# A change to a kernel

A Trainium2 kernel in raw Bass. Each change is traced through the code before it is run; then its result is given, and at the end why.

## The inputs

The reference program's inputs, by name, type and shape:

~~~text
L0_attn_x: float32 [4, 1024, 128]
L0_attn_time_decay: float32 [1, 1, 128]
L0_attn_time_first: float32 [1, 1, 128]
L0_attn_time_mix_k: float32 [1, 1, 128]
L0_attn_time_mix_v: float32 [1, 1, 128]
L0_attn_time_mix_r: float32 [1, 1, 128]
L0_attn_Wk: float32 [128, 128]
L0_attn_Wv: float32 [128, 128]
L0_attn_Wr: float32 [128, 128]
L0_attn_Wo: float32 [128, 128]
L0_ffn_w_gate: int32 [384, 128]
L0_ffn_w_up: int32 [384, 128]
L0_ffn_w_down: int32 [128, 384]
L1_attn_Wq: float32 [128, 128]
L1_attn_bq: float32 [128]
L1_attn_Wk: float32 [128, 128]
L1_attn_bk: float32 [128]
L1_attn_Wv: float32 [128, 128]
L1_attn_bv: float32 [128]
L1_attn_Wo: float32 [128, 128]
L1_attn_bo: float32 [128]
L1_ffn_ln_gamma: float32 [128]
L1_ffn_ln_beta: float32 [128]
L1_ffn_abel_w: float32 [128, 128]
L1_ffn_abel_b: float32 [128]
L1_ffn_moe_gate_w: float32 [128, 8]
L1_ffn_moe_gate_b: float32 [8]
L1_ffn_ew1: float32 [8, 128, 256]
L1_ffn_eb1: float32 [8, 256]
L1_ffn_ew2: float32 [8, 256, 128]
L1_ffn_eb2: float32 [8, 128]
L1_ffn_gens: float32 [3, 128, 128]
L1_ffn_gc_w: float32 [256, 1]
L1_ffn_gc_b: float32 [1]
~~~

## The kernel

This version passes the check below. Parts that the changes do not touch are left out, as marked.

~~~python
from contextlib import ExitStack
import concourse.bass as bass
from concourse import mybir
ALU = mybir.AluOpType
ACT = mybir.ActivationFunctionType
F32 = mybir.dt.float32
F16 = mybir.dt.float16
BF16 = mybir.dt.bfloat16
I32 = mybir.dt.int32
U32 = mybir.dt.uint32
AX = mybir.AxisListType
RMAX = bass.bass_isa.ReduceOp.max
# ... lines 13 to 27 left out
    before = [v for v in range(u) if MM1_BANK[v] == MM1_BANK[u]]
# ... lines 29 to 31 left out
def after(eng, sem, count):
    if isinstance(count, int) and count <= 0:
        return
    eng.wait_ge(sem, count)
# ... lines 36 to 45 left out
    def link(self, instruction, wait=None):
# ... lines 47 to 102 left out
def macaron_kernel(nc, ins, out):
# ... lines 104 to 108 left out
    E, _, EH = ins["L1_ffn_ew1"].shape
# ... lines 110 to 114 left out
    with ctx:
# ... lines 116 to 120 left out
        psum = ctx.enter_context(nc.psum_tensor("bank", [P, 8 * CH], F32))
        bank = [psum[:, i * CH:(i + 1) * CH] for i in range(8)]
# ... lines 123 to 183 left out
        arena = sb("arena", [P, 34600])
# ... lines 185 to 194 left out
        tm = Buffers()
        tm.XN = a.take([1 + 2 * CH])
        tm.PM = a.take([1 + 2 * CH])
        tm.SA = a.take([1 + 2 * CH])
        tm.SB = a.take([1 + 2 * CH])
        tm.d = a.take([2, CH])
        tm.rl = a.take([4, CH])
        tm.ex = a.take([8, CH])
        tm.f2v = a.take([CH])
        tm.e2v = a.take([CH])
        tm.n1 = a.take([CH])
        tm.n2 = a.take([CH])
        tm.num = a.take([CH])
        tm.ns = a.take([CH])
        tm.den = a.take([CH])
        tm.lnd = a.take([CH])
        tm.r0 = a.take([CH])
        tm.t = a.take([CH])
        tm.y0 = a.take([CH])
        tm.sr = a.take([2, CH])
        tm.y = a.take([2, CH])
# ... lines 216 to 237 left out
        mo = Buffers()
        mo.xn = a.take([CH])
        mo.xhi = a.take([2, CH], F16)
        mo.xlo = a.take([2, CH], F16)
        mo.wB = a.take([2, E, CH])
        mo.hw = a.take([4, CH])
        mo.hhi = a.take([8, CH], F16)
        mo.hlo = a.take([8, CH], F16)
        mo.ab = a.take([2, CH])
        mo.dm = a.take([CH])
        mo.r = a.take([CH])
        mo.lgs = a.take([TILES, E])
        mo.top = a.take([TILES, E])
        mo.topi = a.take([TILES, E], U32)
        mo.topf = a.take([TILES, E])
        mo.dtop = a.take([TILES])
        mo.th = a.take([TILES])
        mo.eq = a.take([2, TILES, E])
        mo.sum = a.take([TILES, E])
        mo.diff = a.take([TILES, E])
        mo.wd = a.take([TILES, E])
# ... lines 259 to 286 left out
        mo.wT = a.take([2, CH])
# ... lines 288 to 359 left out
        TM.ex = sem("mix_ex")
# ... lines 361 to 368 left out
        TM.e2v = sem("mix_e2v")
        TM.num = sem("mix_num")
# ... lines 371 to 383 left out
        MO.wpT = sem("moe_wpT")
        MO.wT = sem("moe_wT")
# ... lines 386 to 389 left out
        MO.wd = sem("moe_wd")
# ... lines 391 to 491 left out
        def _(sp):
# ... lines 493 to 531 left out
            def routes(c):
                sp.wait_ge(MO.wT, c + 1)
                for k in range(E // 2):
                    after(sp, MO.wB[k], 16 * c)
                sp.dma_start(wrows[c % 2], mo.wT[0:E, c % 2, :]).then_inc(MO.wd, 16)
                sp.wait_ge(MO.wd, 16 * (c + 1))
# ... lines 538 to 555 left out
        def _(pool):
# ... lines 557 to 592 left out
            def bias_parts():
# ... lines 594 to 598 left out
                for k in range(3):
# ... lines 600 to 602 left out
                    if k < 2:
                        chain.link(pool.tensor_tensor(sm.bias_left[:, k, :], left, sm.bias_part[:, k, :],
                                                      ALU.subtract))
# ... lines 606 to 635 left out
            def low_fold(blocks):
                for g in blocks:
                    pool.wait_ge(S0.fhi, g + 1)
                    pool.tensor_tensor(ew2lo[:, TILES * g:TILES * g + TILES, :].rearrange("p a b -> p (a b)"),
                                       sm.blkT[:, g, :],
                                       ew2hi[:, TILES * g:TILES * g + TILES, :].rearrange("p a b -> p (a b)"),
                                       ALU.subtract).then_inc(S0.flo, 1)
            def ahead(S, first, number):
# ... lines 644 to 648 left out
                if number == 3:
                    pool.wait_ge(S0.small2, 1)
                    pool.memset(mo.wT, 0.0)
            def ffn0(S, first, number):
                def step(i, p, lead, mid, lag):
                    if mid:
                        for j in range(HB if lead else HB - 1):
                            u = HB * p + j
                            pool.wait_ge(S.hhi, HB * i + j + 1)
                            pool.tensor_tensor(f0.hlo[:, u, :], f0.h[:, u % 2, :], f0.hhi[:, u, :],
                                               ALU.subtract).then_inc(S.hlo, 1)
                        if number == 3 and not lag:
# ... lines 661 to 664 left out
            def mixing(S, first, number):
                pool.wait_ge(S.init, 1)
                def step(i, p, far, lead, mid, lag):
                    o = p * CH
                    if mid:
# ... lines 670 to 677 left out
                        pool.tensor_tensor(tm.num, tm.n1, tm.e2v, ALU.add).then_inc(S.num, 1)
                        pool.wait_ge(S.num, 3 * i + 1)
                        pool.wait_ge(S.sr, i + 1)
                        pool.tensor_tensor(tm.ns, tm.num, tm.sr[:, p, :], ALU.mult).then_inc(S.num, 1)
                        pool.wait_ge(S.num, 3 * i + 2)
                        pool.wait_ge(S.dex, 2 * i + 2)
                        pool.tensor_tensor(tm.y0, tm.ns, tm.r0, ALU.mult).then_inc(S.num, 1)
                deep_pipeline(pool, first, NCH, step)
            def experts(S, first, number):
                def step(i, p, lead, mid, lag):
                    def low(u):
                        pool.wait_ge(S.hhi, NU * i + u + 1)
                        pool.tensor_tensor(mo.hlo[:, u % 8, :], mo.hw[:, u % 4, :], mo.hhi[:, u % 8, :],
                                           ALU.subtract).then_inc(S.hlo, 1)
# ... lines 692 to 736 left out
        def _(act):
# ... lines 738 to 773 left out
                        A(sm.R, bank[FOLD.m][:, 0:P], ACT.Copy).then_inc(S0.mt, 1)
            def fold_b():
                for g in range(NU // TILES):
                    act.wait_ge(S0.fm, g + 1)
                    A(ew2hi[:, TILES * g:TILES * g + TILES, :].rearrange("p a b -> p (a b)"),
                      bank[FOLD.out[g % 2]][:, :], ACT.Copy, scale=WS)
                    A(sm.blkT[:, g, :], bank[FOLD.out[g % 2]][:, :], ACT.Copy, scale=WS).then_inc(S0.fhi, 1)
                act.wait_ge(S0.fm, NU // TILES + 1)
                act.wait_ge(S0.consts, N_CONST)
                A(ebw[0:E, :], bank[FOLD.small][0:E, P:2 * P], ACT.Copy, scale=WS).then_inc(S0.fhi, 1)
            def normalise(c, zp, sem, first, number, tiles=range(TILES)):
                scale, bias = (rr, nbias2) if number in (4, 6) else (rstd, nbias)
                if tiles[0] == 0 and isinstance(c, int) and c < first + 3:
                    parts = (3, 4, 4) if number == 5 else (1, 2, 4)
                    act.wait_ge(LN.rstd, 4 * (number - 1) + parts[c - first])
                for t in tiles:
                    tile = tile_of(c - first, t, number)
                    last = A(Z[:, zp, t * P:(t + 1) * P], X[:, bass.ds(tile * P, P)], ACT.Identity,
                             bias=bias[:, bass.ds(tile, 1)], scale=scale[:, bass.ds(tile, 1)])
                if tiles[-1] == TILES - 1:
                    last.then_inc(sem, 1)
            def ahead(S, first, number):
                if number > 1:
                    normalise(first, 0, S.z, first, number)
            def ffn0(S, first, number):
                def step(i, p, lead, mid, lag):
                    def low(j):
                        act.wait_ge(S.h, HB * i + j + 1)
                        A(f0.hhi[:, HB * p + j, :], f0.h[:, (HB * p + j) % 2, :], ACT.Copy).then_inc(S.hhi, 1)
                    for j in range(HB):
                        if lead and mid and j == HB - 1:
                            act.wait_ge(S.tr, i + 2)
                            A(f0.xhi[:, 1 - p, :], bank[0][:, :], ACT.Copy).then_inc(S.xhi, 1)
                        if mid and not lead and j > 1:
                            low(j - 1)
                        if mid:
                            act.wait_ge(S.gu, HB * i + j + 1)
                            A(f0.sg[:, (HB * p + j) % 2, :], bank[1 + (HB * p + j) % 2][:, :], ACT.Silu,
                              scale=QSCALE).then_inc(S.sg, 1)
                        if lead and mid and j == 0:
                            normalise(i + 1, 1 - p, S.z, first, number)
                        if mid and j and (lead or j == 1):
                            low(j - 1)
                        if lag and j == 1:
                            act.wait_ge(S.down_mm, i)
                            A(f0.y, bank[5][:, :], ACT.Copy).then_inc(S.y, 1)
                        if lead and not mid and j == HB - 1:
                            act.wait_ge(S.tr, i + 2)
                            A(f0.xhi[:, 1 - p, :], bank[0][:, :], ACT.Copy).then_inc(S.xhi, 1)
                    if mid:
                        low(HB - 1)
                    if mid and not lag:
                        act.wait_ge(LN.rstd, 4 * number)
                pipeline(act, first, NCH, step, led=number == 1)
            def mixing(S, first, number):
                def step(i, p, far, lead, mid, lag):
                    n = 1 - p
                    def decays(m):
                        act.wait_ge(S.d, 2 * (i + 1) + m + 1)
                        for k, sign in enumerate((-1.0, 1.0) if m == 0 else (1.0, -1.0)):
                            A(tm.rl[:, 2 * m + k, :], tm.d[:, m, :], ACT.Relu, scale=sign).then_inc(S.rl, 1)
                        act.wait_ge(S.rl, 4 * (i + 1) + 2 * m + 2)
                        if m:
                            after(act, S.n12, 2 * i)
                        A(tm.ex[:, 4 * n + 2 * m:4 * n + 2 * m + 2, :], tm.rl[:, 2 * m:2 * m + 2, :], ACT.Exp,
                          scale=-1.0).then_inc(S.ex, 1)
                    if far and lead:
                        normalise(i + 2, p, S.z, first, number)
                    if lead:
                        act.preload_act_table_set("natural_log_exp_and_others")
                        decays(0)
                    if far:
                        act.wait_ge(S.tr, i + 3)
                        after(act, S.kv, 3 * (i + 2))
                        o = 1 + p * CH
                        A(tm.XN[:, o:o + CH], bank[0][:, :], ACT.Copy).then_inc(S.xn, 1)
# ... lines 850 to 855 stand in the diff
                        A(tm.lnd, tm.den, ACT.Ln).then_inc(S.dex, 1)
                        act.wait_ge(S.dex, 2 * i + 1)
                        A(tm.r0, tm.lnd, ACT.Exp, scale=-1.0).then_inc(S.dex, 1)
                    if mid and not lead:
                        fold_b()
                    if lead:
                        if lag:
                            act.wait_ge(S.num, 3 * i - 1)
                        act.wait_ge(S.kv, 3 * (i + 1) + 2)
                        A(tm.sr[:, n, :], bank[3 + 3 * n][:, :], ACT.Sigmoid).then_inc(S.sr, 1)
                deep_pipeline(act, first, NCH, step)
            def experts(S, first, number):
                def step(i, p, lead, mid, lag, onward):
                    def high(c, u):
                        act.wait_ge(S.hw, NU * c + u + 1)
                        after(act, S.mm2, NU * c + u - 7)
                        A(mo.hhi[:, u % 8, :], mo.hw[:, u % 4, :], ACT.Copy).then_inc(S.hhi, 1)
                    def copies(i):
                        act.wait_ge(S.tr, i + 2)
                        A(mo.xn, bank[6][:, :], ACT.Copy).then_inc(S.xn, 1)
                        A(mo.xhi[:, 1 - p, :], bank[6][:, :], ACT.Copy).then_inc(S.xhi, 1)
                    for u in range(NU):
                        if mid:
                            act.wait_ge(S.mm1, NU * i + u + 1)
                            A(bank[MM1_BANK[u]][:, :], bank[MM1_BANK[u]][:, :], ACT.Gelu, scale=1.0 / WS,
                              bias=eb1[:, u:u + 1]).then_inc(S.gelu, 1)
                            if u == 1 and not lag:
                                copies(i)
                            if u:
                                high(i, u - 1)
                        if lead and u == 2 and (lag or not mid):
                            copies(i)
                        if onward and u in (10, 11, 12, 15):
                            normalise(i + 2, p, S.z, first, number, [(10, 11, 12, 15).index(u)])
                        if lag and u == 9:
                            act.wait_ge(S.gate, i)
                            A(bank[6][:, :], bank[6][:, :], ACT.Tanh, scale=0.5, bias=gcbh[:, :]).then_inc(S.tg, 1)
                        if lead and u == 6:
                            act.wait_ge(S.dtop, i + 2)
                            A(mo.th, mo.dtop, ACT.Tanh, scale=0.5).then_inc(S.th, 1)
                        if mid and u == 13:
                            act.wait_ge(S.abel_mm, i + 1)
                            A(mo.ab[:, p, :], bank[7][:, :], ACT.Gelu, scale=1.0 / WS, bias=abel_b[:, :])\
                                .then_inc(S.abel, 1)
                    if mid:
                        high(i, NU - 1)
                    if mid and not lag:
                        act.wait_ge(LN.rstd, 4 * number)
                onward_pipeline(act, first, NCH, step)
            def flow(S, first, number):
                def turned_output(c):
                    act.wait_ge(S.oTp, c + 1)
                    after(act, S.out, c)
                    A(fl.oT, bank[4], ACT.Copy).then_inc(S.oT, 1)
                for i in range(-1, NCH + 1):
                    a, b, c = i + 1, i, i - 1
                    now = 0 <= b < NCH
                    if 1 <= c:
                        turned_output(c - 1)
                    if a < NCH:
                        act.wait_ge(S.tr, a + 1)
                        after(act, S.vp, a)
                        A(fl.xT, bank[1], ACT.Copy).then_inc(S.xT, 1)
                    if now:
                        act.wait_ge(S.pr2, b + 1)
                        A(fl.cum2, psum[:, 3 * CH:5 * CH], ACT.Copy).then_inc(S.snap2, 1)
                        act.preload_act_table_set("natural_log_exp_and_others")
                        act.wait_ge(S.con, b + 1)
                        A(fl.cs, fl.con[:, TILES * HEADS:2 * TILES * HEADS], ACT.Exp, scale=place_inv[:, b:b + 1])\
                            .then_inc(S.cs, 1)
                    if a < NCH:
                        act.wait_ge(S.qkp, a + 1)
                        after(act, S.qq, a - 1)
                        qk = fl.qk[:, a % 2, :].rearrange("p (s b c) -> p b s c", s=2, c=P)
                        for m in range(2):
                            A(qk[:, 2 * m:2 * m + 2, :, :], bank[1 + m].rearrange("p (b s c) -> p b s c", b=2, c=P),
# ... lines 932 to 957 left out
        def _(dve):
            TS, TT, STT = dve.tensor_scalar, dve.tensor_tensor, dve.scalar_tensor_tensor
            flat = "p a b -> p (a b)"
            halves = "p (a b) -> p a b"
            def setup():
# ... lines 963 to 966 left out
                STT(out=sm.rr[:, :, 0:P], in0=sm.G, scalar=1.0 / TAYLOR, in1=sm.ident3, op0=ALU.mult, op1=ALU.add)\
# ... lines 968 to 972 left out
                def low(k):
                    dve.wait_ge(S0.f0hi, k + 1)
                    TT(f0lo[:, k, :], bank[k][:, 0:HB * P], f0hi[:, k, :], ALU.subtract).then_inc(S0.f0lo, 1)
                for n, k in enumerate(range(TAYLOR - 1, 0, -1)):
                    for r in range(NROT):
                        dve.wait_ge(S0.hp, NROT * n + r + 1)
                        if k > 1:
                            STT(out=sm.rr[:, r, 0:P], in0=bank[5 + r][:, 0:P], scalar=1.0 / k,
# ... lines 981 to 993 left out
                for i in range(SQUARINGS):
                    for r in range(NROT):
                        dve.wait_ge(S0.loop_pe, NROT * i + r + 1)
                        STT(out=sm.rr[:, r, :], in0=sm.rr[:, r, :], scalar=2.0, in1=bank[5 + r][:, 0:2 * P],
# ... lines 998 to 1009 left out
                TT(f0.xlo[:, 0, :], bank[0][:, :], f0.xhi[:, 0, :], ALU.subtract).then_inc(FF.xlo, 1)
# ... lines 1011 to 1019 left out
                STT(out=ew1lo[:, :, :], in0=sm.ew1, scalar=gamma_s[:, 0:1], in1=ew1hi[:, :, :], op0=ALU.mult,
                    op1=ALU.subtract)
                STT(out=ablo[:, :], in0=sm.ab, scalar=gamma_s[:, 0:1], in1=abhi[:, :], op0=ALU.mult,
                    op1=ALU.subtract)
# ... lines 1024 to 1037 left out
                    last = dve.bn_stats(stats[:, bass.ds(tile, 1), :], X[:, bass.ds(tile * P, P)])
                last.then_inc(LN.bn, 1)
            norm_chain = Chain(dve, LN.dve)
            def variances(number, last):
                chunks = slice(NCH - 1, NCH) if last else slice(1 if number == 1 else 0, NCH - 1)
                dve.wait_ge(LN.bn, NCH * number - 1 - (not last))
                variance_of(chunks, number if number == 6 else 0, LN.var)
            def variance_of(chunks, number, sem):
                part = lambda whole: chunk_cols(whole, chunks, number)
                col = lambda k: part(stats[:, :, k:k + 1].rearrange("p t o -> p (t o)"))
                nm, m, v = part(nmean[:, :]), part(halfd[:, :]), part(var[:, :])
                link = norm_chain.link
                TT(m, col(1), col(4), ALU.subtract).then_inc(LN.dve, 1)
                TT(v, col(2), col(5), ALU.add).then_inc(LN.dve, 1)
                norm_chain.n += 2
                link(STT(out=nm, in0=col(1), scalar=-1.0, in1=col(4), op0=ALU.mult, op1=ALU.subtract))
                TS(nm, nm, 0.5, None, ALU.mult).then_inc(LN.dve, 1)
                norm_chain.n += 1
                link(STT(out=m, in0=m, scalar=0.25, in1=m, op0=ALU.mult, op1=ALU.mult))
                STT(out=v, in0=v, scalar=1.0 / P, in1=m, op0=ALU.mult, op1=ALU.add).then_inc(sem, 1)
            def ahead(S, first, number):
                if number > 1:
                    variances(number, True)
            def add_to_x(c, first, in0, scalar, sem, number=0):
                xc = X[:, bass.ds((c - first) * CH, CH)]
                if number in STRIDED:
                    xc = X4[:, :, bass.ds(c - first, 1), :]
                    in0 = in0.rearrange("p (b n c) -> p b n c", b=TILES, n=1)
                STT(out=xc, in0=in0, scalar=scalar, in1=xc, op0=ALU.mult, op1=ALU.add).then_inc(sem, 1)
            def finish_x(c, first, in0, scalar, sem, count):
                add_to_x(c, first, in0, scalar, sem)
                wait_apart(dve, sem, count)
                tile_stats(c - first)
            def ffn0(S, first, number):
                if first == 0:
                    dve.memset(spare[:, 1:2], 0.0).then_inc(S.x, CREDIT)
                def step(i, p, lead, mid, lag):
                    if lag and not mid:
                        variances(number + 1, False)
                    if mid:
                        for j in range(HB):
                            if lead and j == HB - 1:
                                dve.wait_ge(S.xhi, i + 2)
                                TT(f0.xlo[:, 1 - p, :], bank[0][:, :], f0.xhi[:, 1 - p, :], ALU.subtract)\
                                    .then_inc(S.xlo, 1)
                            u = (HB * p + j) % 2
                            dve.wait_ge(S.sg, HB * i + j + 1)
                            after(dve, S.hlo, HB * i + j - 1)
                            STT(out=f0.h[:, u, :], in0=bank[3 + u][:, :], scalar=QSCALE, in1=f0.sg[:, u, :],
                                op0=ALU.mult, op1=ALU.mult).then_inc(S.h, 1)
                    if mid and not lag and number == FOLD.stage:
                        fold_a()
                    if lead and not mid:
                        dve.wait_ge(S.xhi, i + 2)
                        TT(f0.xlo[:, 1 - p, :], bank[0][:, :], f0.xhi[:, 1 - p, :], ALU.subtract)\
                            .then_inc(S.xlo, 1)
                    if lag:
                        dve.wait_ge(S.down, i)
                        add_to_x(i - 1, first, bank[7][:, :], 0.5 * QSCALE, S.x)
                        if mid and not lead:
                            u = HB * p + HB - 1
                            dve.wait_ge(S.hhi, HB * i + HB)
                            dve.wait_ge(S.hlo, HB * i + HB - 1)
                            TT(f0.hlo[:, u, :], f0.h[:, u % 2, :], f0.hhi[:, u, :], ALU.subtract).then_inc(S.hlo, 1)
                        wait_apart(dve, S.x, i + CREDIT)
                        tile_stats(i - 1 - first)
                pipeline(dve, first, NCH, step, led=number == 1)
            def mixing(S, first, number):
                w, u = wneg[:, 0:1], tvec[:, 1:2]
                dve.memset(tm.XN[:, 0:1], 0.0)
                dve.memset(tm.PM[:, 0:1], FAR)
                dve.memset(tm.SA[:, 0:1], 0.0)
                dve.memset(tm.SB[:, 0:1], 0.0).then_inc(S.init, 1)
                dve.wait_ge(S.init, 1)
                dve.memset(spare[:, 1:2], 0.0).then_inc(S.x, CREDIT)
                def step(i, p, far, lead, mid, lag):
# ... lines 1114 to 1119 stand in the diff
                        dve.wait_ge(S.kv, 3 * (i + 1) + 1)
                        dve.tensor_tensor_scan(tm.PM[:, now], w.to_broadcast([P, CH]), k,
                                               tm.PM[:, c:c + 1] if n else FAR, ALU.add, ALU.max).then_inc(S.pm, 1)
                        dve.wait_ge(S.pm, i + 2)
                        after(dve, S.rl, 4 * (i + 1))
                        STT(out=tm.d[:, 0, :], in0=tm.PM[:, before], scalar=w, in1=k, op0=ALU.add,
                            op1=ALU.subtract).then_inc(S.d, 1)
                        STT(out=tm.d[:, 1, :], in0=k, scalar=u, in1=tm.PM[:, before], op0=ALU.add,
                            op1=ALU.subtract).then_inc(S.d, 1)
                    if lag:
# ... lines 1130 to 1139 stand in the diff
                        dve.wait_ge(S.kv, 3 * i + 3)
                        dve.wait_ge(S.ex, 2 * i + 1)
                        TT(tm.f2v, f2, v, ALU.mult).then_inc(S.f2v, 1)
# ... lines 1143 to 1152 stand in the diff
                        dve.wait_ge(S.out, i)
                        finish_x(i - 1, first, bank[7][:, :], -1.0, S.x, i + CREDIT)
                deep_pipeline(dve, first, NCH, step)
            def experts(S, first, number):
                own = Chain(dve, S.own, 9)
                if first == 0:
                    dve.memset(spare[:, 1:2], 0.0).then_inc(S.x, CREDIT)
                ZADD = (8, 11, 12, 14)
                def step(i, p, lead, mid, lag):
                    if lag and not mid and number < 6:
                        variances(number + 1, False)
                    n = 1 - p
                    for u in range(NU):
                        if lag and u == 3:
                            dve.wait_ge(S.mm2, NU * i)
                            dve.wait_ge(S.abel, i)
                            STT(out=mo.dm, in0=bank[5][:, :], scalar=0.5 / WS, in1=mo.ab[:, n, :],
                                op0=ALU.mult, op1=ALU.subtract).then_inc(S.dm, 1)
                        if mid:
                            dve.wait_ge(S.gelu, NU * i + u + 1)
                            if u % (2 * EB) == 0:
                                dve.wait_ge(S.wB[u // (2 * EB)], 16 * i + 16)
                            after(dve, S.hlo, NU * i + u - 3)
                            TT(mo.hw[:, u % 4, :], bank[MM1_BANK[u]][:, :], mo.wB[:, p, u // EB, :], ALU.mult)\
                                .then_inc(S.hw, 1)
                        if lead and u == 3:
                            dve.wait_ge(S.xhi, i + 2)
                            TT(mo.xlo[:, n, :], bank[6][:, :], mo.xhi[:, n, :], ALU.subtract).then_inc(S.xlo, 1)
                        if lead and u in ZADD:
                            if u == ZADD[0]:
                                dve.wait_ge(S.z, i + 2)
                                if isinstance(i, int) and i < first + 1:
                                    dve.wait_ge(LN.rstd, 4 * number - (3 if i + 1 == first else 0))
                            k = tile_of(i + 1 - first, ZADD.index(u), number)
                            tile, c = X[:, bass.ds(k * P, P)], bass.ds(k, 1)
# ... lines 1188 to 1193 stand in the diff
                                op1=ALU.mult).then_inc(S.m, 1)
                            dve.wait_ge(S.m, i)
                            STT(out=mo.r, in0=bank[6][:, :], scalar=0.5, in1=mo.ab[:, n, :], op0=ALU.mult,
                                op1=ALU.add).then_inc(S.r, 1)
                        if lead and u == 4:
                            own.at(i + 1)
                            dve.wait_ge(S.logits, i + 2)
                            own.link(TT(mo.lgs, bank[7][:, 0:TILES * E].rearrange("p (t e) -> p t e", e=E),
                                        gate_b4[:, :, :], ALU.add), wait_apart)
                            for t in range(TILES):
                                last = dve.max(mo.top[:, t, :], mo.lgs[:, t, :])
                            own.link(last)
                            TT(mo.dtop.rearrange("p (t o) -> p t o", o=1), mo.top[:, :, 0:1], mo.top[:, :, 1:2],
                               ALU.subtract).then_inc(S.dtop, 1)
                            for t in range(TILES):
                                last = dve.max_index(mo.topi[:, t, :], mo.top[:, t, :], mo.lgs[:, t, :])
                            own.link(last)
                            own.link(dve.tensor_copy(mo.topf, mo.topi))
                        if lead and u == 6:
                            for m in range(2):
                                own.link(TT(mo.eq[:, m, :, :], iota8[:, :, :],
                                            mo.topf[:, :, m:m + 1].to_broadcast([P, TILES, E]), ALU.is_equal))
                            own.link(TT(mo.sum, mo.eq[:, 0, :, :], mo.eq[:, 1, :, :], ALU.add))
                            own.link(TT(mo.diff, mo.eq[:, 0, :, :], mo.eq[:, 1, :, :], ALU.subtract))
                        if lead and u == 7:
                            dve.wait_ge(S.th, i + 2)
                            share = mo.th.rearrange("p (t o) -> p t o", o=1).to_broadcast([P, TILES, E])
                            own.link(TT(mo.wd, mo.diff, share, ALU.mult))
                            own.close()
                            TT(mo.wd, mo.wd, mo.sum, ALU.add).then_inc(S.wpair, 1)
                        if lag and u == 13:
                            dve.wait_ge(S.rT, i)
                            dve.wait_ge(S.zadd, i)
                            if first == 0:
# ... lines 1228 to 1237 stand in the diff
                def turn(c, b):
                    for h in range(2):
                        n = 2 * (TILES * c + b) + h
                        dve.wait_ge(S.s, n + 1)
                        dve.wait_ge(S.qq, c + 1)
                        query = fl.qq[:, c % 2, b * P + h * P // 2:b * P + (h + 1) * P // 2]
                        query = query.rearrange("p (h o d) -> p h o d", d=HD, o=1)
                        TT(fl.prod[:, b % 2, h * CH:(h + 1) * CH].rearrange("p (h m d) -> p h m d", d=HD, m=HD),
                           bank[5 + h].rearrange("p (h m d) -> p h m d", d=HD, m=HD),
                           query.to_broadcast([P, HEADS // 2, HD, HD]), ALU.mult).then_inc(S.prod, 1)
                    dve.wait_ge(S.prod, 2 * (TILES * c + b) + 2)
                    after(dve, S.oTp, c - 1)
                    dve.tensor_reduce(fl.o1[:, c % 2, b * P:(b + 1) * P],
                                      fl.prod[:, b % 2, :].rearrange("p (x d) -> p x d", d=HD), AX.X, ALU.add)\
                        .then_inc(S.o1, 1)
                def row_dots(count, x, cum, out, sem_pr, sem):
                    STT(out=fl.pr, in0=x, scalar=FLOW_EPS, in1=cum, op0=ALU.add, op1=ALU.mult).then_inc(sem_pr, 1)
                    dve.wait_ge(sem_pr, count)
                    dve.tensor_reduce(out, fl.pr.rearrange("p (g d) -> p g d", d=HD), AX.X, ALU.add)\
                        .then_inc(sem, 1)
                def leave(c):
                    dve.wait_ge(S.out, c + 1)
                    add_to_x(c, first, bank[0], 1.0, S.x, number)
                    wait_apart(dve, S.x, c + 1)
                    tile_stats(c, number)
                dve.wait_ge(S0.place, 1)
                for i in range(-1, NCH + 1):
                    a, b, c = i + 1, i, i - 1
                    now = 0 <= b < NCH
                    if 0 <= c:
                        turn(c, 0)
                        turn(c, 1)
                    if 1 <= c:
                        leave(c - 1)
                    if b == NCH:
                        variances(number + 1, False)
                    if now:
                        dve.wait_ge(S.c2, b + 1)
                        row_dots(b + 1, fl.qk[:, b % 2, :], psum[:, 3 * CH:5 * CH], fl.con, S.pr2, S.con)
                    if 0 <= c:
                        turn(c, 2)
                    if now:
                        dve.wait_ge(S.ccp, b + 1)
                        dve.reciprocal(fl.rc, bank[3][:, 0:G]).then_inc(S.rc, 1)
                        dve.wait_ge(S.rc, b + 1)
                        after(dve, S.kc, b)
                        STT(out=fl.comp, in0=fl.cs, scalar=place[:, b:b + 1], in1=fl.rc, op0=ALU.mult, op1=ALU.mult)\
                            .then_inc(S.comp, 1)
                        dve.wait_ge(S.sa, b + 1)
                        dve.wait_ge(S.r1, b + 1)
                        after(dve, S.qq, b)
                        TT(fl.f, fl.r1[:, 0:G], fl.sa, ALU.mult).then_inc(S.f, 1)
                    if now and b:
                        dve.wait_ge(S.bd, b)
                        after(dve, S.oTp, b - 1)
                        TT(fl.bdm[:, b % 2, :].rearrange("p (b x) -> p b x", b=TILES),
                           bank[7].rearrange("p (b x) -> p b x", b=TILES),
                           blockones[:, :].rearrange("p (o x) -> p o x", o=1).to_broadcast([P, TILES, P]), ALU.mult)\
                            .then_inc(S.bdm, 1)
                    if a < NCH:
                        dve.wait_ge(S.c1, a + 1)
                        row_dots(a + 1, fl.qk[:, a % 2, :], psum[:, CH:3 * CH], fl.den, S.pr, S.den1)
                        dve.wait_ge(S.den1, a + 1)
                        after(dve, S.f, a)
                        dve.reciprocal(fl.r1, fl.den).then_inc(S.r1, 1)
                        dve.wait_ge(S.r1, a + 1)
                        after(dve, S.w2, a)
                        TS(fl.rn, fl.r1, place[:, a:a + 1], None, ALU.mult).then_inc(S.rn, 1)
                    if 0 <= c:
                        turn(c, 3)
                leave(NCH - 1)
            setup()
            stages(dve, ffn0, mixing, experts, flow, ahead)
        @block.tensor
        def _(pe):
# ... lines 1313 to 1393 left out
            def ffn0(S, first, number):
                def step(i, p, lead, mid, lag):
                    for j in range(HB):
# ... lines 1397 to 1406 left out
                        if lag and j == 1:
# ... lines 1408 to 1414 left out
                        if number == FOLD.stage and mid and not lag and j == 1:
# ... lines 1416 to 1418 left out
                    if lag:
# ... lines 1420 to 1425 left out
                pipeline(pe, first, NCH, step, led=number == 1)
            def mixing(S, first, number):
                pe.wait_ge(S.init, 1)
                def step(i, p, far, lead, mid, lag):
                    if mid and not lead:
                        pe.wait_ge(S.xn, NCH)
                        pe.wait_ge(S.d, 2 * NCH)
                        pe.wait_ge(S.sr, NCH)
                        pe.wait_ge(S.e2v, NCH - 1)
                        fold_a()
                    if far:
                        turn_chunk(Z, p, S.z, i + 3, S.tr)
                    if lag:
                        pe.wait_ge(S.y, i)
                        after(pe, S.x, i - 1 + CREDIT)
                        for t in range(TILES):
                            tok = slice(t * P, (t + 1) * P)
                            last = mm(bank[7][:, tok], tm.y[:, 1 - p, tok], woT[:, :], start=True, stop=True)
                        last.then_inc(S.out, 1)
                    if mid and not lead:
                        fold_b()
                    if far:
                        o = p * CH
                        pe.wait_ge(S.xn, i + 3)
                        for m in (0, 2, 1):
                            if mid and m == 0:
                                pe.wait_ge(S.d, 2 * (i + 1))
                            if mid and m == 2:
                                pe.wait_ge(S.sr, i + 1)
                            if mid and m == 1:
                                pe.wait_ge(S.e2v, i + 1)
                            to = bank[1 + 3 * p + m][:, :]
                            mm(to, wnow[:, m, :], tm.XN[:, o + 1:o + 1 + CH], start=True, stop=False)
                            mm(to, wlast[:, m, :], tm.XN[:, o:o + CH], start=False, stop=True).then_inc(S.kv, 1)
                deep_pipeline(pe, first, NCH, step)
            def experts(S, first, number):
                TAIL = {0: (10,), 1: (11, 12), 2: (13, 14), 3: (15,)}
                def step(i, p, lead, mid, lag):
                    n = 1 - p
                    def second(c, cp, u):
                        pe.wait_ge(S.hlo, NU * c + u + 1)
                        if u == 0:
                            after(pe, S.dm, c)
                            mm(bank[5][:, :], ebw[:, :], mo.wT[:, cp, :], start=True, stop=False,
                               skip_group_check=True)
                        three(bank[5][:, :], ew2hi[:, u, :], ew2lo[:, u, :], mo.hhi[:, u % 8, :],
                              mo.hlo[:, u % 8, :], start=False, stop=(u == NU - 1)).then_inc(S.mm2, 1)
                    for u in range(NU):
                        if mid:
                            if u == 0:
                                pe.wait_ge(S.xlo, i + 1)
                            after(pe, S.hw, NU * i + bank_free(u))
                            three(bank[MM1_BANK[u]][:, :], ew1hi[:, u, :], ew1lo[:, u, :], mo.xhi[:, p, :],
                                  mo.xlo[:, p, :]).then_inc(S.mm1, 1)
                        for v in TAIL.get(u, ()) if lag else ():
                            second(i - 1, n, v)
                        if mid and u >= SKEW:
                            second(i, p, u - SKEW)
                        if lead and u == 1:
                            after(pe, S.x, i)
                            turn_chunk(Z, n, S.z, i + 2, S.tr, 6)
                        if lag and u == 8:
                            pe.wait_ge(S.abel, i)
                            if lead:
                                pe.wait_ge(S.xlo, i + 2)
                            mm(bank[6][:, :], gate_ab[:, :], mo.ab[:, n, :], start=True, stop=False,
                               skip_group_check=True)
                            pe.wait_ge(S.dm, i)
                            mm(bank[6][:, :], gate_dm[:, :], mo.dm, start=False, stop=True,
                               skip_group_check=True).then_inc(S.gate, 1)
                        if lead and u == 3:
                            pe.wait_ge(S.xn, i + 2)
                            if mid:
                                pe.wait_ge(S.wT, i + 1)
                            after(pe, S.abel, i)
                            for t in range(TILES):
# ... lines 1502 to 1508 stand in the diff
                                last = tr(bank[6][:, tok], mo.r[:, tok], ident[:, :])
                            last.then_inc(S.rT, 1)
                        if lead and u == 10:
                            pe.wait_ge(S.wpair, i + 2)
                            for t in range(TILES):
                                last = tr(bank[7][0:E, t * P:(t + 1) * P], mo.wd[:, t, :], ident[:, :])
                            last.then_inc(S.wpT, 1)
                        if mid and u == 12:
                            if lead:
                                pe.wait_ge(S.wT, i + 2)
                            three(bank[7][:, :], abhi[:, :], ablo[:, :], mo.xhi[:, p, :], mo.xlo[:, p, :])\
                                .then_inc(S.abel_mm, 1)
                pipeline(pe, first, NCH, step)
            def flow(S, first, number):
                pe.wait_ge(S0.bias_rows, CH // (2 * P) + 2 * TILES)
                pe.wait_ge(S.init, 2)
                G = TILES * HEADS
                def tile(t):
                    return slice(t * P, (t + 1) * P)
                def add(dst, w, x, start, stop):
                    return mm(dst, w, x, start=start, stop=stop, skip_group_check=True)
                def states(c, b):
                    pe.wait_ge(S.kv, TILES * c + b + 1)
                    for h in range(2):
                        after(pe, S.prod, 2 * (TILES * c + b) + h - 1)
                        mm(bank[5 + h], until[:, :], fl.kv[:, b, h * CH:(h + 1) * CH], start=True, stop=True)\
                            .then_inc(S.s, 1)
                def running(to, x, carry):
                    for m in range(2):
                        add(bank[to + m], until[:, :], x[:, (1 - m) * CH:(2 - m) * CH], True, False)
                        last = add(bank[to + m], last_row[:, :], carry[:, m * CH:(m + 1) * CH], False, True)
                    return last
                def turned_output(c):
                    pe.wait_ge(S.o1, TILES * c + TILES)
                    pe.wait_ge(S.qqT, c + 1)
                    after(pe, S.bdm, c)
                    pe.wait_ge(S.pr2, min(c + 2, NCH))
                    pe.wait_ge(S.snap2, min(c + 2, NCH))
                    for t in range(TILES):
                        if c:
                            add(bank[4][:, tile(t)], fl.bdm[:, c % 2, tile(t)], fl.qqT[:, c % 2, tile(t)],
                                True, False)
                        last = add(bank[4][:, tile(t)], fl.o1[:, c % 2, tile(t)], ident[:, :], c == 0, True)
                    last.then_inc(S.oTp, 1)
                def project(c):
                    pe.wait_ge(S.oT, c + 1)
                    pe.wait_ge(S.v, min(c + 3, NCH))
                    add(bank[0], ones3[:, :], bias_rows[:, 2, :], True, False)
                    for t in range(TILES):
                        last = add(bank[0][:, tile(t)], fl.oT[:, tile(t)], fw[:, 3, :], False, t == TILES - 1)
                    last.then_inc(S.out, 1)
                for i in range(-1, NCH + 1):
                    a, b, c = i + 1, i, i - 1
                    now = 0 <= b < NCH
                    if 1 <= c:
                        turned_output(c - 1)
                    if 0 <= c:
                        states(c, 1)
                    if 1 <= c:
                        project(c - 1)
                    if a < NCH:
                        after(pe, S.pr, a)
                        after(pe, S.snap1, a)
                        turn_chunk(Z, a % 2, S.z, a + 1, S.tr, 1)
                    if now:
                        pe.wait_ge(S.w2, b + 1)
                        after(pe, S.snap2, b)
                        after(pe, S.qqT, b)
                        after(pe, S.oT, b - 1)
                        running(3, fl.w2, fl.cum2).then_inc(S.c2, 1)
                    if a < NCH:
                        pe.wait_ge(S.xT, a + 1)
                        for m in range(2):
                            add(bank[1 + m], ones3[:, :], bias_rows[:, 0, :], True, False)
                            for n in range(2):
# ... lines 1584 to 1650 left out
~~~

## The check

Each version is built for the chip and then run in the instruction-level simulator with its race detector on. The run must end, and the outputs must be finite and agree with the reference within bounds. A version can fail by a data race, a semaphore race, a deadlock, NaN or inf, wrong values, a read of memory that it has not written, or a refusal by the build. The simulator fills memory that was never written with NaN and refuses most reads of bytes that still belong to an earlier tile.

## Change 1, to the kernel above

~~~diff
--- before.py
+++ after.py
@@ -850,6 +850,7 @@
                     if lead:
                         decays(1)
                     if mid and not lead:
+                        act.preload_act_table_set("natural_log_exp_and_others")
                         fold_a()
                     if mid:
                         act.wait_ge(S.den, i + 1)
@@ -1114,6 +1115,11 @@
                     if lag and not mid:
                         variances(number + 1, False)
                     n, o = 1 - p, p * CH
+                    def gated():
+                        dve.wait_ge(S.t, i)
+                        dve.wait_ge(S.num, 3 * i)
+                        STT(out=tm.y[:, n, :], in0=tm.t, scalar=2.0, in1=tm.y0, op0=ALU.subtract, op1=ALU.mult)\
+                            .then_inc(S.y, 1)
                     if lead:
                         c = n * CH
                         k, before, now = bank[1 + 3 * n][:, :], slice(c, c + CH), slice(c + 1, c + 1 + CH)
@@ -1130,10 +1136,8 @@
                         dve.wait_ge(S.dex, 2 * i)
                         dve.wait_ge(S.den, i)
                         TT(tm.t, tm.den, tm.r0, ALU.mult).then_inc(S.t, 1)
-                        dve.wait_ge(S.t, i)
-                        dve.wait_ge(S.num, 3 * i)
-                        STT(out=tm.y[:, n, :], in0=tm.t, scalar=2.0, in1=tm.y0, op0=ALU.subtract, op1=ALU.mult)\
-                            .then_inc(S.y, 1)
+                        if lead or not mid:
+                            gated()
                     if mid:
                         f1, f2, e2 = (tm.ex[:, 4 * p + k, :] for k in (0, 1, 3))
                         v, now = bank[2 + 3 * p][:, :], slice(o + 1, o + 1 + CH)
@@ -1143,10 +1147,14 @@
                         dve.tensor_tensor_scan(tm.SB[:, now], f1, f2, tm.SB[:, o:o + 1] if p else 0.0,
                                                ALU.mult, ALU.add).then_inc(S.scans, 1)
                         dve.wait_ge(S.ex, 2 * i + 2)
+                        if lag and not lead:
+                            dve.wait_ge(S.num, 3 * i - 2)
                         TT(tm.e2v, e2, v, ALU.mult).then_inc(S.e2v, 1)
                         dve.wait_ge(S.f2v, i + 1)
                         dve.tensor_tensor_scan(tm.SA[:, now], f1, tm.f2v, tm.SA[:, o:o + 1] if p else 0.0,
                                                ALU.mult, ALU.add).then_inc(S.scans, 1)
+                        if lag and not lead:
+                            gated()
                         dve.wait_ge(S.n12, 2 * i + 1)
                         TT(tm.den, tm.n2, e2, ALU.add).then_inc(S.den, 1)
                     if lag:
@@ -1188,6 +1196,10 @@
                             last = TS(tile, tile, keep[:, c], shift[:, c], ALU.mult, ALU.add)
                             if u == ZADD[-1]:
                                 last.then_inc(S.zadd, 1)
+                        if lead and u == 10:
+                            dve.wait_ge(S.wpT, i + 2)
+                            after(dve, S.wd, 16 * i)
+                            dve.tensor_copy(mo.wT[0:E, n, :], bank[7][0:E, :]).then_inc(S.wT, 1)
                         if lag and u == 10:
                             dve.wait_ge(S.tg, i)
                             STT(out=bank[6][:, :], in0=bank[6][:, :], scalar=1.0, in1=mo.dm, op0=ALU.add,
@@ -1228,10 +1240,6 @@
                                 finish_x(i - 1, first, bank[6][:, :], 0.5, S.x, i + CREDIT)
                             else:
                                 add_to_x(i - 1, first, bank[6][:, :], 0.5, S.x, number)
-                        if lead and u == 10:
-                            dve.wait_ge(S.wpT, i + 2)
-                            after(dve, S.wd, 16 * i)
-                            dve.tensor_copy(mo.wT[0:E, n, :], bank[7][0:E, :]).then_inc(S.wT, 1)
                 pipeline(dve, first, NCH, step)
             def flow(S, first, number):
                 G = TILES * HEADS
@@ -1502,7 +1510,7 @@
                                 last = mm(bank[7][:, t * E:(t + 1) * E], mo.xn[:, t * P:(t + 1) * P], gate_g[:, :],
                                           start=True, stop=True)
                             last.then_inc(S.logits, 1)
-                        if lag and u == 12:
+                        if lag and u == 13:
                             pe.wait_ge(S.r, i)
                             for t in range(TILES):
                                 tok = slice(t * P, (t + 1) * P)
~~~

### Trace

1. The hunks, in order.
 - ACT `mixing`, `mid and not lead`: a table preload goes in front of `fold_a()`.
 - DVE `mixing`: `gated()` wraps the waits on `S.t` and `S.num` and the STT that writes `tm.y[:, n, :]`.
 - DVE lag block: `gated()` stays there only `if lead or not mid`.
 - DVE mid block, `lag and not lead`: a wait `S.num >= 3*i - 2` precedes `tm.e2v`, and `gated()` follows the SA scan.
 - DVE `experts`, u=10: the copy bank[7] → `mo.wT` moves ahead of the `S.tg` block.
 - PE `experts`: the transposes of `mo.r` into bank 6 move from u=12 to u=13.

2. Preload. Could a function miss its table? The visible body of ACT `fold_a` uses `ACT.Copy`, which the Trainium skill's ScalarE page lists among the filler functions of every set. `Ln` and `Exp` follow, both in the named set. The later `Sigmoid` is under `lead`, so it does not run on this trip. No buffer is touched.

3. Which trips run `gated()`? With N = NCH: at i=0 lag is false and nothing runs. At i=1..N-2 lead holds and it stays in its old place. At i=N-1 it is late. At i=N mid is false and it stays in its old place. Each lag trip runs it exactly once, so `S.y` gets the same total, and `n`, `i` are bound before the call.

4. At i=N-1 the old `S.num >= 3*i` also guarded the DVE writes that followed. What guards them now?
 - `tm.e2v`: Pool reads it in `tm.num`, the first of three increments; chunk i-1 brings `S.num` to 3(i-1)+1 = 3i-2. The new wait is exactly that.
 - SB scan: Pool's n2 for chunk i-2, the last to read this half of SB, must be finished; n2 for chunk i-1 comes after it on Pool. DVE waits `S.dex >= 2*i` before `tm.t`; that is r0 of chunk i-1, after `den` of chunk i-1, which waited `S.n12 >= 2*(i-1)+1` and read `tm.n2`. So n2 is finished.
 - SA scan: n1 of chunk i-1 feeds `tm.num`, and `S.num >= 3i-2` is already met. The line between n1 and `tm.num` is left out (670–677), but `tm.num` reads `tm.n1` on the same engine.
 - `tm.f2v`: its reader is the SA scan on DVE itself, and the wait `S.den >= i` covers it, since `den` of chunk i-1 follows that scan on DVE.

5. Can later writers overtake the delayed STT? It reads `tm.t` and `tm.y0`. Pool writes y0 of chunk i after `S.dex >= 2*i + 2`, hence after ACT's r0, hence after `act.wait_ge(S.den, i + 1)`. DVE issues that `den` after `gated()` in its strict FIFO. `tm.t` is rewritten only by DVE at i=N. `tm.den` is overwritten after the wait on `S.t` in `gated()`, which covers the `tm.t` read, and ACT's `lnd` read ended by `S.dex >= 2*i`. The slot `tm.y[:, n]` was last read for `S.out` = i-1, which DVE awaited in the previous trip.

6. Does the late `S.y` close a cycle at i=N-1? PE waits `S.e2v >= NCH - 1`, met by trip N-2, runs `fold_a`, then waits `S.y >= N-1`. DVE needs `S.num >= 3i-2` and `3i`, both from Pool's previous chunk, and the ex and kv values that were made earlier. None needs PE's output product. ACT's `fold_a` depends on PE's, which comes before the y wait. PE `fold_b` now follows more DVE work, so its bank guard is only stronger.

7. `mo.wT` copy. At trip i, u=10, DVE has already issued hw 10. It waits `S.wpT >= i + 2`: PE u=10 after `S.wpair`, which DVE raised at u=7. PE before that needs gate (`S.dm`, DVE u=3) and hlo of earlier units; never `S.r`, which DVE raises after the copy. No cycle there. Slot n was read by the `ebw` matmul of chunk i-1, covered by `S.mm2 >= NU*i` at u=3. Bank 7: abel's matmul at u=12 still waits `S.wT >= i + 2`. SP keeps `S.wd >= 16*i`. At i=-1 the lag block is absent and the order of DVE's instructions does not change.

8. PE at u=13: mm1(13) and the second product come first, then `S.r >= i`, raised by DVE at u=10. DVE's u=13 work needs mm1(13), then `S.rT`; PE reaches both without anything later from DVE. The abel matmul at u=12 now precedes the wait on r, which frees ACT's u=13 abel. Bank 6: the transposes still wait for `S.r`, whose producer was bank 6's last reader; the next trip's `turn_chunk` to bank 6 waits `S.x >= i`, after DVE's add. At i=N, u=13 still runs. Does ACT's `mo.ab[:, p]` write hit a reader? Its slot p held chunk i-2, used a trip earlier, and ACT has seen hw of chunk i.

9. No fault is found. The riskiest access is the last-trip `tm.e2v` write moved ahead of the `3*i` wait; `dve.wait_ge(S.num, 3 * i - 2)` closes it. The forecast is a pass, with small doubt over the lines left out of Pool's mixing.

Verdict before the run: it passes the check (chance of passing: 88 in 100).

### Result

The version passed the check. It also gave the right result on a Trainium2 chip.

## Why change 1 passed

A near version failed with a data race:

~~~text
RaceCondition: Single-core race (core 0)
WRITE(arena) without proper synchronization with prior op READ(arena) which is Pool instruction #132, but this WRITE is only synchronized with Pool instructions through #130.
Prior Instruction I-588 :  PL TensorTensor wait:S[mix_e2v]>=7 out=[dt.float32@arena_set+13316:[[34600, 128], [1, 512]]] in=[dt.float32@arena_set+12292:[[34600, 128], [1, 512]], dt.float32@arena_set+11780:[[34600, 128], [1, 512]]] op=AluOpType.add  update:S[mix_num]++1
[cut]
~~~

From that version to this one:

~~~diff
--- before.py
+++ after.py
@@ -1148,4 +1148,6 @@
                                                ALU.mult, ALU.add).then_inc(S.scans, 1)
                         dve.wait_ge(S.ex, 2 * i + 2)
+                        if lag and not lead:
+                            dve.wait_ge(S.num, 3 * i - 2)
                         TT(tm.e2v, e2, v, ALU.mult).then_inc(S.e2v, 1)
                         dve.wait_ge(S.f2v, i + 1)
~~~

The weak point is the last `mid` trip, `lag and not lead`. There `gated()`, with its `dve.wait_ge(S.num, 3 * i)`, now comes after the new chunk's writes of `tm.f2v`, `tm.SB`, `tm.e2v` and `tm.SA`. In the kernel before the change that wait stood ahead of `TT(tm.e2v, e2, v, ALU.mult)`, and it also held off the rewrite of `tm.e2v` until Pool had read the old value.

The near version lacks only the two lines with `dve.wait_ge(S.num, 3 * i - 2)`. Its message names the reader: a Pool add with `wait:S[mix_e2v]>=7` and `update:S[mix_num]++1`, which is `tensor_tensor(tm.num, tm.n1, tm.e2v, ALU.add)` of chunk 6. Summing the `take` sizes from offset 0 puts `tm.e2v` at 11780, `tm.n1` at 12292 and `tm.num` at 13316, as in the message. The writer is not named; it is likely the `tm.e2v` product of trip 7. The write was ordered only through Pool #130, while the read is #132.

The add of chunk 6 raises `S.num` to 3*6+1 = 19, and 3*7-2 = 19, so the added wait is met by that add's own increment. The rule comes from the message: a write must be synchronized with a prior read by another engine.

The trace in hindsight. The forecast was right. Step 4 decided it: it picked the `tm.e2v` rewrite and the count 3i-2.

Step 5 is false in "was last read for `S.out` = i-1". Slot n last held chunk i-3, whose product brings `S.out` to i-2; the previous trip's wait for i-1 covers it.

Step 8 is false in "next trip's `turn_chunk` to bank 6 waits `S.x >= i`". With i the current trip, the next trip waits for i+1.

Step 7 names the wrong engine in "SP keeps `S.wd >= 16*i`": that wait is DVE's, `after(dve, S.wd, 16 * i)`, and SP's transfer raises the count.

None of these changes the verdict. Step 2 assigned the Copy line to `fold_a` although its header is left out, and step 4 relied on left-out Pool lines for n1 and n2. The simulator pass settles those orders for the checker, and a correct chip result was given separately.

To carry over. When a wait is moved later past writes on the same engine, list each buffer those writes reuse and check that a remaining wait counts the other engine's last read of it.
